# A change to a kernel

A Trainium2 kernel in raw Bass. Each change is traced through the code before it is run; then its result is given, and at the end why.

## The inputs

From the reference program:

~~~python
kernel_name = 'mk_gnn_resnorm_d4_gnn_r32_d0b686'
~~~

The reference program's inputs, by name, type and shape:

~~~text
x: float32 [3125, 256]
src: int32 [50000]
dst: int32 [50000]
edge_attr_3: float32 [50000, 3]
edge_weight: float32 [50000]
L0_gnn_weight: float32 [512, 256]
L0_gnn_bias: float32 [256]
L1_gnn_W: float32 [256, 256]
L1_gnn_a_src: float32 [8, 32]
L1_gnn_a_dst: float32 [8, 32]
L1_gnn_edge_W: float32 [256, 3]
L1_gnn_edge_b: float32 [256]
L1_gnn_bias: float32 [256]
L2_gnn_W_gcn: float32 [256, 64]
L2_gnn_b_gcn: float32 [64]
L2_gnn_g0: float32 [64]
L2_gnn_beta0: float32 [64]
L2_gnn_W1: float32 [64, 256]
L2_gnn_a_src1: float32 [4, 64]
L2_gnn_a_dst1: float32 [4, 64]
L2_gnn_b1: float32 [256]
L2_gnn_g1: float32 [256]
L2_gnn_beta1: float32 [256]
L2_gnn_W2: float32 [256, 256]
L2_gnn_a_src2: float32 [4, 64]
L2_gnn_a_dst2: float32 [4, 64]
L2_gnn_b2: float32 [256]
L2_gnn_g2: float32 [256]
L2_gnn_beta2: float32 [256]
L3_gnn_l0_w1: float32 [256, 256]
L3_gnn_l0_b1: float32 [256]
L3_gnn_l0_g1: float32 [256]
L3_gnn_l0_be1: float32 [256]
L3_gnn_l0_w2: float32 [256, 256]
L3_gnn_l0_b2: float32 [256]
L3_gnn_l0_g2: float32 [256]
L3_gnn_l0_be2: float32 [256]
L3_gnn_l1_w1: float32 [256, 256]
L3_gnn_l1_b1: float32 [256]
L3_gnn_l1_g1: float32 [256]
L3_gnn_l1_be1: float32 [256]
L3_gnn_l1_w2: float32 [256, 256]
L3_gnn_l1_b2: float32 [256]
L3_gnn_l1_g2: float32 [256]
L3_gnn_l1_be2: float32 [256]
L3_gnn_l2_w1: float32 [256, 256]
L3_gnn_l2_b1: float32 [256]
L3_gnn_l2_g1: float32 [256]
L3_gnn_l2_be1: float32 [256]
L3_gnn_l2_w2: float32 [256, 256]
L3_gnn_l2_b2: float32 [256]
~~~

## The kernel

This version passes the check below. Parts that the changes do not touch are left out, as marked.

~~~python
from contextlib import ExitStack
import concourse.bass as bass
from concourse import mybir
P = 128
N = 3125
NT = 25
NP = NT * P
E = 50000
ET = 392
EB, EQ = 4, 98
S = ET + NT - 1
SB, SQ = 4, 104
UN, HU = 16, 8
RS = 96
RING = [0, 1, 2, 3, 4, 7]
CW = 512
# ... lines 17 to 22 left out
HOLD, GRP = 8, 5
# ... lines 24 to 29 left out
D = 256
GW = 272
# ... lines 32 to 38 left out
L0K = S // L0H
QU = 4
AK = 2 * 32 + 3 * 4
TRASH = NP
NACC = 4
# ... lines 44 to 57 left out
def build(nc, a):
    with ExitStack() as ctx:
        def sb(name, shape, dt=F32):
            return ctx.enter_context(nc.sbuf_tensor(name, shape, dt))
# ... lines 62 to 65 left out
        shared_sb = sb("shared_sb", [P, 5 * HU * GW])
        slots = shared_sb[:, 0:2 * L0H * GW].rearrange("p (u w) -> p u w", u=2 * L0H)
        cols = shared_sb[:, UN * GW:UN * GW + 2 * NP].rearrange("p (c n) -> p c n", c=2)
        resid_sb = sb("resid_sb", [P, 3 * HU * GW])
        resid = resid_sb[:, 0:NT * D].rearrange("p (t d) -> p t d", t=NT)
        eight = lambda buf, j: buf[:, j * HU * GW:(j + 1) * HU * GW].rearrange("p (u w) -> p u w", u=HU)
        accum = sb("accum", [P, NT, GW])
        score_sb = sb("score_sb", [P, NT * GW + 2 * S * 8])
        hrows = score_sb[:, 0:NT * GW].rearrange("p (t w) -> p t w", t=NT)
        accum_t = accum[:, :, :].rearrange("p t w -> p (t w)")[:, 0:2 * NP].rearrange("p (c n) -> p c n", c=2)
        early_sb = sb("early_sb", [P, HU * GW])
        of_resid, of_shared, of_h, of_early = [[eight(buf, j) for j in range(n)] for buf, n in ((resid_sb, 3), (shared_sb, 5), (score_sb, 3), (early_sb, 1))]
# ... lines 78 to 80 left out
        def place(g, i, h):
            return h + (3 if g == 0 else 6) if i is LAPS else h
        alpha = score_sb[:, NT * GW:NT * GW + S * 8].rearrange("p (s h) -> p s h", s=S)
        peak = score_sb[:, NT * GW + S * 8:NT * GW + 2 * S * 8].rearrange("p (s h) -> p s h", s=S)
        counts = sb("counts", [P, S], F16)
        carry_d = sb("carry_d", [EQ, NC])
        src_x = sb("src_x", [P, S], I32)
        src_xf, adj_xf, adj_f, ew_x = [early_sb[:, j * S:(j + 1) * S] for j in range(4)]
        adj_x = adj_xf.bitcast(I32)
        lo_w = sb("lo_w", [P, 2, 2, P], BF16)
        lo_hot = sb("lo_hot", [P, UN // QU, P], BF16)
        not_lo = sb("not_lo", [P, QU, NT], BF16)
# ... lines 93 to 99 stand in the diff
        with_first = sb("with_first", [SQ, SB, P])
        with_last = sb("with_last", [SQ, SB, P])
        carry_ok = sb("carry_ok", [8, S + 1])
        through_f = sb("through_f", [8, S])
        through_r = sb("through_r", [8, S])
        iota = sb("iota", [P, CW])
        iota_p = sb("iota_p", [P, 1])
        iota_m = sb("iota_m", [P, 1])
        ident = sb("ident", [P, P])
        before = sb("before", [P, P])
        ones = sb("ones", [P, P])
        idx_a = sb("idx_a", [P, RS], I32)
# ... lines 112 to 114 left out
        weights = sb("weights", [P, 4, GW])
        rows = sb("rows", [P, len(ROWS), D])
        vecs = sb("vecs", [P, len(COLS), 2])
        stats = sb("stats", [P, NT, 8])
        mv = sb("mv", [P, NT, 2])
        bnst = sb("bnst", [P, 2, len(BN_CHUNKS), 6])
        bnmv = sb("bnmv", [P, 2, 2])
        bnsc = sb("bnsc", [P, 2, 4])
        attr_w = sb("attr_w", [AK, D])
        attr_wb = sb("attr_wb", [AK, D], BF16)
        carry_c = sb("carry_c", [SQ, SB, 8])
        te_last_i = sb("te_last_i", [EQ, EB, 1], I32)
# ... lines 127 to 133 stand in the diff
        apart = flat_p[:, 2176:2176 + 2 * QU * P].rearrange("p (h e) -> p h e", h=2)
        hot_t = flat_o[:, 0:2 * QU * P].rearrange("p (h e) -> p h e", h=2)
        hot_k = flat_s[:, 1024:1024 + 2 * QU * P].bitcast(BF16).rearrange("p (h n e) -> p h n e", h=2, n=2)
        enc = accum[:, 0:16, 0:D]
        segs = accum[0:SQ, :, :].rearrange("p t w -> p (t w)")[:, 0:8 * SB * P].rearrange("p (h b e) -> p h b e", h=8, b=SB)
        flat_a = accum[:, :, :].rearrange("p t w -> p (t w)")
        flat_h = score_sb[:, 0:NT * GW]
        wide = flat_a[:, 16 * GW:16 * GW + UN * P].bitcast(BF16).rearrange("p (q n e) -> p q n e", q=UN // QU, n=2)
        src_b = flat_a[:, 0:152].bitcast(BF16)[:, 0:3 * 4 * NT].rearrange("p (m h t) -> p m h t", m=3, h=4)
        dst_b = flat_a[:, 152:152 + NT * 12].bitcast(BF16).rearrange("p (t m h) -> p t m h", t=NT, m=3)
        src_b8 = flat_a[:, 6400:6400 + 3 * 8 * NT // 2].bitcast(BF16).rearrange("p (m n) -> p m n", m=3)
        src_r8 = flat_p[:, 0:8 * NT]
        hot_b = flat_a[:, 1024:1024 + 2 * UN // QU * QU * P].bitcast(BF16).rearrange("p (q n e) -> p q n e", q=2 * UN // QU, n=2)
        src_r = flat_a[:, 456:456 + 4 * NT].rearrange("p (h t) -> p h t", h=4)
        dst_r = flat_a[:, 556:556 + NT * 8].rearrange("p (t h) -> p t h", t=NT)
        flat_c = shared_sb[:, UN * GW:UN * GW + 2 * NP]
# ... lines 150 to 153 left out
        hi_b = flat_a[0:SQ, 0:256].bitcast(BF16).rearrange("p (b e) -> p b e", b=SB)
        drow_b = flat_a[0:SQ, 256:512].bitcast(BF16).rearrange("p (b e) -> p b e", b=SB)
        hi_i = flat_a[0:SQ, 512:1024].rearrange("p (b e) -> p b e", b=SB).bitcast(I32)
        ew_g = flat_a[0:SQ, 1024:1536].rearrange("p (b e) -> p b e", b=SB)
        srow_i = flat_c[0:SQ, 2048:2560].rearrange("p (b e) -> p b e", b=SB).bitcast(I32)
        attr_g = flat_c[0:SQ, 2560:4608].rearrange("p (b e) -> p b e", b=SB)
        attr_b = flat_a[0:SQ, 3072:3072 + SB * 6 * P].bitcast(BF16).rearrange("p (b m e) -> p b m e", b=SB, m=3)
        mask_t = flat_c[0:EQ, 4608:4608 + EB * S].rearrange("p (b s) -> p b s", b=EB)
        tmp = flat_a[:, 0:2048]
        first_keys, last_keys = flat_o[0:8, 1024:1024 + S], flat_o[0:8, 1440:1440 + S]
        carry, carry2 = flat_a[0:8, 4352:4352 + S + 2], flat_a[0:8, 4800:4800 + S]
        edge_keys = flat_c[0:SQ, 6272:6272 + 2 * SB * 8].rearrange("p (n b e) -> p n b e", n=2, b=SB)
        neigh_t = flat_a[:, 0:NT * D].rearrange("p (t c n) -> p t c n", t=NT, c=DC)
        l0 = resid[:, :, :].rearrange("p t d -> p (t d)")
        wide0 = flat_a[:, 2048:2560].bitcast(BF16).rearrange("p (h e) -> p h e", h=2)
        hot_t0 = flat_o[:, 0:1024].rearrange("p (h e) -> p h e", h=2)
        wide_src = flat_a[:, 3072:3072 + 2 * L0H * P].rearrange("p (h e) -> p h e", h=2)
# ... lines 171 to 177 left out
        flat_k = score_sb[:, NT * GW:NT * GW + 2 * S * 8]
        def edge_rows(j):
            return flat_k[0:EQ, j * EB * P:(j + 1) * EB * P].rearrange("p (b e) -> p b e", b=EB)
        adj_d, adj_s, adj_c, adj_p, adj_n = [edge_rows(j).bitcast(I32) for j in range(5)]
        adj_row, adj_m, adj_t = edge_rows(5), edge_rows(6), edge_rows(7)
        prev_i = flat_k[0:EQ, 8 * EB * P:8 * EB * P + 1].bitcast(I32)
        prev_f = flat_k[0:EQ, 8 * EB * P + EB:8 * EB * P + EB + 1]
        carry_j = flat_k[0:EQ, 8 * EB * P + 2 * EB:8 * EB * P + 2 * EB + 1]
        no_key = flat_k[0:S - ET, 9 * EB * P:9 * EB * P + P]
        lo_rows = flat_k[0:SQ, 5216:5472].bitcast(BF16).rearrange("p (b e) -> p b e", b=SB)
        lo_rows_i = flat_k[0:SQ, 5472:5984].rearrange("p (b e) -> p b e", b=SB).bitcast(I32)
        counted_f = flat_k[:, 4800:4800 + S]
# ... lines 190 to 197 stand in the diff
        peak_n = score_sb[:, NT * GW + S * 8:NT * GW + S * 8 + NT * 8].rearrange("p (t h) -> p t h", t=NT)
        src_ht = small[:, :, :].rearrange("p t h -> p (t h)").rearrange("p (h t) -> p h t", h=8)
        node_s = hrows[:, :, D:D + 16]
        flat_al = score_sb[:, NT * GW:NT * GW + S * 8]
        flat_pk = score_sb[:, NT * GW + S * 8:NT * GW + 2 * S * 8]
        h_gcn = flat_al[:, 0:NT * 3 * 32].bitcast(BF16).rearrange("p (t m d) -> p t m d", t=NT, m=3)
        rest_gcn = flat_pk[:, 0:NT * 64].rearrange("p (t d) -> p t d", t=NT)
        c_gcn = flat_pk[:, 1600:1600 + 2 * 64].rearrange("p (k d) -> p k d", k=2)
        cb_gcn = flat_pk[0:EQ, 1856:1856 + 3 * 32].bitcast(BF16).rearrange("p (m d) -> p m d", m=3)
        folded = flat_pk[:, 2496:2496 + 2 * D].rearrange("p (c d) -> p c d", c=2)
        crest_gcn = flat_pk[0:EQ, 2240:2240 + 64]
        h_gin = shared_sb[:, 0:NT * 3 * D // 2].bitcast(BF16).rearrange("p (t m d) -> p t m d", t=NT, m=3)
        c_gin = shared_sb[:, NT * 3 * D // 2:NT * 3 * D // 2 + 2 * EQ].rearrange("p (c w) -> p c w", c=2)
        cb_gin = score_sb[0:EQ, 10240:10240 + 3 * D // 2].bitcast(BF16).rearrange("p (m d) -> p m d", m=3)
        rest_gin = score_sb[:, 11776:11776 + 4 * D].rearrange("p (r d) -> p r d", r=4)
        ps = ctx.enter_context(nc.psum_tensor("ps", [P, 8, 512], F32))
# ... lines 214 to 223 left out
        t_neigh = [dram(f"t_neigh{k}", (NP + P, D)) for k in range(NACC)]
        t_attr = dram("t_attr", (S, 12 * P), BF16)
        gath = [sem(f"gath{c}") for c in range(NACC)]
        wide_in = [sem(f"wide_in{q}") for q in range(UN // QU)]
        lo_in = [sem(f"lo_in{h}") for h in range(2)]
        src_in = [sem(f"src_in{h}") for h in range(2)]
        wide0_in = [sem(f"wide0_in{h}") for h in range(2)]
        hot_in = wide_in + src_in + wide0_in
        hot_kept = [sem(f"hot_kept{h}") for h in range(2)]
        idx_ready = sem("idx_ready")
        msg_ready = sem("msg_ready")
        oh_ready = sem("oh_ready")
        step_mm = sem("step_mm")
        step_acc = sem("step_acc")
        w_ready = sem("w_ready")
        dv = sem("dv")
# ... lines 240 to 245 stand in the diff
            return [(n + end, c) for n, c in names]
        def by_layer(name, *counts):
            return [(f"{name}{k}", c) for k, c in enumerate(counts)]
        turns = [(n, NT) for n in ("x2", "gcnt", "gatt1", "gatt2", "l2r", "x3", "gint0", "gint1")]
        dense = ("gcn", "gin0", "gin1", "gin2")
        parts = [(f"{c}{n}", 1 if c else (5 if n == "gcn" else NT)) for n in dense for c in ("", "c")]
        products = [(n, NT) for n in ("gcn", "gat1", "gat2", "gin_last")]
        gin = [(n, 2 * len(NODE_CHUNKS)) for n in ("gin_mm1_0", "gin_mm2_0", "gin_mm1_1", "gin_mm2_1", "gin_mm1_2")]
        norms = [(n, 1) for n in ("gcn", "gat1", "gat2", "gin0a", "gin0b", "gin1a", "gin1b", "gin2a")]
        rooted = [("ln0", NG), ("deg", 1), ("ln1", NG)] + [(n, 1) for n in ("bn_gcn", "bn_gat1", "bn_gat2")] + [("ln2", NC)] + [(n, 1) for n in ("bn_gin0a", "bn_gin0b",
                                   "bn_gin1a", "bn_gin1b", "bn_gin2a")] + [("ln3", NG)]
# ... lines 257 to 278 left out
        def done(name):
            if name not in stage:
                stage[name] = (sem("s_" + name), 0)
            return stage[name][0]
        def count(name, n):
            return done(name), stage[name][1] + n
# ... lines 285 to 287 left out
        counts_at = [16 * (L0K if u < NACC else 0) + 16 * ((EDGES_T - u + 2 * NACC - 1) // (2 * NACC)) for u in range(2 * NACC)]
        def written(j):
            u = j % (2 * NACC)
            return (moved + gath)[u], 16 * (L0K if u < NACC else 0) + 16 * (j // (2 * NACC) + 1)
        def landed(g, i, c):
            return gath[c % NACC], counts_at[NACC + c % NACC] + 16 * GU * (S // (NACC * GU) * g + RS // (NACC * GU) * i + c // NACC + 1)
# ... lines 294 to 315 left out
        def _(sp):
# ... lines 317 to 341 left out
            def on_each(t, first, n):
                return t[bass.ds(first, n), :].rearrange("s e -> (s e)").unsqueeze(0).to_broadcast([P, n * P])
            sp.wait_ge(*count("key_out", 32))
            with sp.Fori(0, L0IT) as i:
                for q in range(L0N):
# ... lines 347 to 349 left out
                    sp.sem_inc(done("sp_go"), 1)
                    sp.dma_start(wide0[:, h, :], on_each(t_drel, i * L0U + q * L0H, L0H)).then_inc(wide0_in[h], 16)
                    sp.dma_start(wide_src[:, h, :], on_each(t_src, i * L0U + q * L0H, L0H)).then_inc(src_in[h], 16)
                    sp.wait_ge(*count("counted", k + 1))
                    sp.wait_ge(*count("key_used", k + 1))
                    sp.sem_inc(done("sp_go"), 1)
                    sp.dma_start(wide_key[:, h, :], on_each(t_key, i * L0U + q * L0H, L0H)).then_inc(key_in[h], 16)
            sp.wait_ge(*count("l0_scat_all", 1))
            for name, n in (("l0_pre", L0K + 2), ("l0_msg", L0K + 2), ("l0_sidx", L0K), ("counted", L0K + 2), ("key_eq", L0K + 1)):
                sp.wait_ge(*count(name, n))
            for g in range(NG):
                if g >= 2:
                    sp.wait_ge(*count("l0_summed", g - 1))
                if g == 2:
# ... lines 364 to 370 stand in the diff
                sp.wait_ge(*(count("node_mm", product_at["l0", NT - 1] + 1), count("gcnt_ev", NT), count("gat_in2", NC))[k])
                if k == 1:
                    for h in range(2):
                        sp.wait_ge(hot_kept[h], 16 * (S // QU // 2) + 16)
                def load_lo(i, h):
                    sp.wait_ge(*count("lo_hot", (2 * (S // UN) + 1) * k + 2 * i + h + 1))
                    sp.sem_inc(done("sp_go"), 1)
                    sp.dma_start(lo_w[:, h, :, :], t_lo[bass.ds(i * (UN // QU) + 2 * h, 2), :, :].rearrange("k p e -> p k e")).then_inc(lo_in[h], 16)
                sp.wait_ge(*count("lo_out", 16 * (S // UN + 1)))
                load_lo(0, 0)
                load_lo(0, 1)
                if k > 0:
                    def fetch_hot(i, q, first=False):
                        if not first:
                            sp.wait_ge(*count("dst_mm", S // QU * k + 8 * i + q - 5))
                        sp.sem_inc(done("sp_go"), 1)
                        sp.dma_start(hot_b[:, q, :, :].rearrange("p n e -> p (n e)"),
                                     t_hot[bass.ds(8 * i + q, 1), :, :].rearrange("a p e -> p (a e)")).then_inc(hot_in[q], 16)
                    for q in range(8):
                        fetch_hot(0, q, first=True)
# ... lines 391 to 399 left out
                def keep(i, q):
                    sp.wait_ge(*count("hot_k", 4 * i + q + 2))
                    sp.sem_inc(done("sp_go"), 1)
                    sp.dma_start(t_hot[bass.ds(4 * i + q, 1), :, :].rearrange("a p e -> p (a e)"),
                                 hot_k[:, q % 2, :, :].rearrange("p n e -> p (n e)")).then_inc(hot_kept[q % 2], 16)
                def fetch(i, q):
                    sp.wait_ge(*count("hot_s", 4 * i + q + 1))
                    sp.sem_inc(done("sp_go"), 1)
                    for j, t in enumerate((t_hi, t_drel)):
                        sp.dma_start(wide[:, q, j, :], on_each(t, i * UN + q * QU, QU)).then_inc(wide_in[q], 16)
                def fetch_attr(i, q):
                    sp.wait_ge(*count("attr_clear", 1))
# ... lines 412 to 434 stand in the diff
            def ring_in(into, lap, first, last):
                for j in range(first, last):
                    at = lap * NC * GRP + j
                    n, g = (j % 2, j // 2) if into == "gin" and j < 2 * GRP else (j // GRP, j % GRP)
                    if at >= HOLD:
                        sp.wait_ge(adj_used, at - HOLD + 1)
                    put(ring[into][:, at % HOLD, :, :].rearrange("p c w -> p (c w)"), adj_view[SEQ[n], g], adj_in[at % HOLD])
            def own_rows(k):
                sp.wait_ge(step_mm, RS + k * S + (LAPS - 1) * RS + 3 * HU)
                put(hrows[:, 0:3 * HU, 0:D], table[k][0:3 * HU * P, :].rearrange("(t p) d -> p t d", p=P), done("h_back"))
            score_rows(0)
            sp.wait_ge(*count("l1_ev", NT))
            put(weights[:, 2:4, 0:64], a["L2_gnn_W_gcn"].rearrange("(c p) n -> p c n", p=P), done("ld_gcn"))
            for u in range(NACC):
# ... lines 449 to 451 left out
            for u in range(NACC):
                sp.wait_ge(gath[u], counts_at[NACC + u] + 16 * GU * (S // (NACC * GU)))
# ... lines 454 to 478 left out
            for g in range(NG):
                first, last = GRP * g, min(GRP * g + GRP, whole)
                sp.wait_ge(*count("norm3", g + 1))
                put(a["out"][first * P:last * P, :].rearrange("(t p) d -> p t d", p=P), resid[:, first:last, :], done("out"))
# ... lines 483 to 485 left out
        def _(pool):
            pool.memset(prev_i, -1).then_inc(done("carry_set"), 1)
            pool.memset(flat_a[:, 6400:6400 + D], 0.0).then_inc(done("zeroed"), 1)
# ... lines 489 to 492 left out
            for b in range(SB):
                at = bass.IndirectOffsetOnAxis(ap=te_i[:, b:b + 1], axis=0)
# ... lines 495 to 498 left out
            pool.sem_inc(done("hot_s"), UN // QU)
            def l0_scatter(k, q, first=False):
                pool.wait_ge(*count("l0_evac", k + 3))
                pool.wait_ge(*count("l0_sidx", k + 1))
                for u in range(L0H):
                    if not first:
                        pool.wait_ge(moved[u], 16 * k)
                    pool.sem_inc(done("l0_prev" if u == L0H - 1 else "pool_go"), 1)
                    pool.indirect_dma_start(t_neigh[u], bass.IndirectOffsetOnAxis(ap=idx_b[:, q * L0H + u:q * L0H + u + 1], axis=0),
                                            msg[:, q * L0H + u, :], None, compute_op=ALU.add).then_inc(moved[u], 16)
            pool.sem_inc(done("l0_prev"), 3)
            pool.wait_ge(*count("zero_tab", 16 * NACC))
            l0_scatter(0, 0, first=True)
# ... lines 512 to 516 left out
            for u in range(L0H):
                pool.wait_ge(moved[u], 16 * L0K)
            pool.sem_inc(done("l0_scat_all"), 1)
            def adjacency():
                pool.wait_ge(*count("adj_zero", 16 * NT))
                pool.wait_ge(*count("counts", 1))
                for j in range(EDGES_T):
                    if j >= 2 * NACC:
                        pool.wait_ge(*written(j - 2 * NACC))
                    pool.indirect_dma_start(t_adj, bass.IndirectOffsetOnAxis(ap=adj_x[:, j:j + 1], axis=0), counts[:, j:j + 1],
                                            None).then_inc((moved + gath)[j % (2 * NACC)], 16)
            def carry_ends(name, ready):
                pool.wait_ge(*ready)
                for i, n in enumerate(SEQ):
                    if i >= 2:
                        pool.wait_ge(*count("agg_mm_" + name, i - 1))
                    pool.sem_inc(done("pool_go"), 1)
                    pool.tensor_scalar(ends_at[0:EQ, i % 2, :], iota[0:EQ, :], carry_d[:, n:n + 1], None, ALU.is_equal).then_inc(done("ends_" + name), 1)
            def gathers(g, tab, w, ready, n):
                def four(i, c, first=False):
                    if c >= 2:
                        pool.wait_ge(*landed(g, i, c - 2))
                    elif not first:
                        pool.wait_ge(*landed(g, i - 1, RS // GU + c - 2))
                    pool.sem_inc(done("pool_go"), 1)
                    at = place(g, i, c // 2)
                    for u in range(c % 2 * GU, c % 2 * GU + GU):
                        pool.indirect_dma_start(around[g][at][:, u, 0:w], None, tab, bass.IndirectOffsetOnAxis(ap=idx_a[:, at * HU + u:at * HU + u + 1], axis=0)
                                                ).then_inc(gath[c % NACC], 16)
                def into(i, h, first=False):
                    pool.wait_ge(idx_ready, (S // HU) * g + (RS // HU) * i + h + 1)
                    pool.sem_inc(done("pool_go"), 1)
                    four(i, 2 * h, first)
                    four(i, 2 * h + 1, first)
# ... lines 551 to 556 left out
                for h in range(RS // HU):
                    if g == 0 and h == 8:
                        looked_up()
                    into(0, h, first=(g == 0 and h == 0))
                with pool.Fori(1, LAPS) as i:
                    for h in range(RS // HU):
                        into(i, h)
                for h in range(LEFT):
                    into(LAPS, h)
            adjacency()
            for u in range(2 * NACC):
                pool.wait_ge((moved + gath)[u], counts_at[u])
            pool.memset(early_sb[:, :].rearrange("p (u w) -> p u w", w=GW)[:, :, D + 8:D + 9], 1.0).then_inc(done("early_one"), 1)
            gathers(0, table[0], D, "table0", 16)
            carry_ends("gcn", (step_mm, RS + S))
            for k in (1, 2):
                gathers(k, table[k], D, f"table{k}", 16)
            for l in range(3):
                carry_ends(f"gin{l}", (step_mm, RS + 3 * S) if l == 0 else count(f"agg_mm_gin{l - 1}", NC))
        @block.tensor
# ... lines 577 to 583 stand in the diff
            tn_regs = [pe.alloc_register(f"pe_tn{u}") for u in range(UN)]
            def tiles_of(first, n):
                pe.load(tn_regs[0:n], tn_i[0:1, bass.ds(first, n)])
                return [pe.snap(r, min_val=0, max_val=NT - 1) for r in tn_regs[0:n]]
            def turn(name, f_in, src, bank, ready, tiles=range(NT)):
                for t in tiles:
                    pe.wait_ge(*ready(t))
                    if t >= 4:
                        pe.wait_ge(*count(name + "_ev", t - 3))
                    for c in range(max(1, f_in // P)):
                        w = min(f_in, P)
                        last = pe.transpose(ps[0:w, bank + t % 4, c * P:c * P + P], src(t, c), ident[:, :])
# ... lines 596 to 619 left out
            def l0_x(k, h):
# ... lines 621 to 623 left out
                for u in range(L0H):
                    mm = pe.matmul(ps[:, 2 * h + u // 2, (u % 2) * D:(u % 2) * D + D], hot_t0[:, h, u * P:(u + 1) * P],
                                   hrows[:, bass.ds(at[u], 1), 0:D], start=True, stop=True)
# ... lines 627 to 644 left out
            for q in range(L0N):
                l0_quarter(L0K - L0N + q, q if q < L0N - 1 else L0N + 1)
            def product(kind, t, parts):
# ... lines 648 to 650 left out
                for j, (lhs, rhs) in enumerate(parts):
                    mm = pe.matmul(ps[:, 4 + n % 4, 0:GW if kind == "l1" else D], lhs, rhs, start=(j == 0), stop=(j == len(parts) - 1))
# ... lines 653 to 660 left out
            def first_layer_nodes():
                pe.wait_ge(*count("l0_evac", L0K + 2))
                pe.wait_ge(*count("l0_msg", L0K + 2))
# ... lines 664 to 667 left out
                for g in range(NG + 2):
                    if g < NG:
                        now = range(GRP * g, GRP * g + GRP)
                        pe.wait_ge(*count("l0_summed", g + 1))
                        for t in now:
                            turned_tile("l0", t, flat_a[:, t * D:(t + 1) * D])
# ... lines 674 to 676 left out
                    if g >= 2:
# ... lines 678 to 682 left out
                        for t in now:
                            pe.wait_ge(*count("node_turn_ev", turn_at["l1", t] + 1))
                            product("l1", t, [(cols[:, c, t * P:(t + 1) * P], weights[:, c, 0:GW]) for c in range(DC)])
                pe.wait_ge(*count("l1_ev", NT))
            first_layer_nodes()
            def node_rows(name, chunks, p, w, ready, tiles=range(NT)):
                for t in tiles:
                    pe.wait_ge(*ready(t))
                    if t >= 4:
                        pe.wait_ge(*count(name + "_ev", t - 3))
                    for j, c in enumerate(chunks):
                        mm = pe.matmul(ps[:, 4 + t % 4, 0:w], cols[0:p, j, t * P:(t + 1) * P], weights[0:p, c, 0:w],
# ... lines 695 to 701 stand in the diff
                ahead = 2 if k == 0 else 1
                def sixteen_steps(i, half):
                    at = tiles_at(i * UN)
# ... lines 705 to 714 stand in the diff
                        pe.wait_ge(*count("lo_hot", 2 + (2 * (S // UN) + 1) * k + 2 * i + q // 2 + 1))
                        for b in range(2 if k == 0 else 1):
                            to = slice(2 * b, 2 * b + 2) if k == 0 else slice(0, QU)
                            n_to = 2 if k == 0 else QU
                            pe.matmul(ps[:, b if k == 0 else q % 2, 0:n_to * NT * H], lo_hot[:, q, :],
                                      not_lo[:, to, :].unsqueeze(2).to_broadcast([P, n_to, H, NT]), start=True, stop=False)
                        if k == 0:
                            pe.wait_ge(*count("hot_k", n + 2))
                        else:
                            pe.wait_ge(hot_in[4 * half + q], 32 * (S // UN) + 16 * (S // UN // 2) * (k - 1) + 8 * (i - half) + 16)
                        for j in range(QU):
                            out = ps[:, j // 2, (j % 2) * NT * H:(j % 2 + 1) * NT * H] if k == 0 else ps[:, q % 2, j * NT * H:(j + 1) * NT * H]
# ... lines 727 to 734 left out
                        for j in range(QU):
                            hot = hot_t[:, q % 2, j * P:(j + 1) * P] if k == 0 else hot_b[:, 4 * half + q, 1, j * P:(j + 1) * P]
                            if k == 0:
                                mm = pe.matmul(ps[:, 4 + j, 0:GW], hot, hrows[:, bass.ds(at[q * QU + j], 1), :], start=True, stop=True)
                            else:
                                mm = pe.matmul(ps[:, 2 + q % 2, 24 * j:24 * j + 24], hot, dst_b[:, bass.ds(at[q * QU + j], 1), :, :],
# ... lines 741 to 876 left out
            for k in (1, 2):
                pe.wait_ge(*count(f"ld_gat{k}", 16))
                pe.wait_ge(*count(f"folded{k}", 1))
                node_rows(f"gat{k}", (0,) if k == 1 else (2, 3), 64 if k == 1 else P, GW, lambda t: count(f"gat_in{k}", t // CT + 1))
# ... lines 881 to 917 left out
        def _(act):
            act.sem_inc(done("l0_evac"), 2)
            act.sem_inc(done("enc_done"), 2)
            act.sem_inc(done("hot_k"), 1)
            for h in range(2):
                act.sem_inc(hot_kept[h], 16)
            act.wait_ge(*count("zeroed", 1))
            no_sums = flat_a[:, 6400:6400 + D].unsqueeze(1).to_broadcast([P, NT + 1, D])
            for k in range(NACC):
# ... lines 927 to 930 left out
            def l0_evac(i, q):
# ... lines 932 to 936 left out
                act.wait_ge(key_in[h], 8 * (k - h) + 16)
                act.wait_ge(*count("key_eq", k + 1))
                at = [bass.ds(i * L0U + q * L0H + 2 + u, 1) for u in range(2)]
# ... lines 940 to 946 left out
            act.sem_inc(done("key_eq"), 1)
            act.sem_inc(done("key_used"), 2)
            nothing = flat_a[:, 6400:6400 + CW // 2].bitcast(F16).unsqueeze(1).to_broadcast([P, NC, CW])
            by_source = t_adj.rearrange("(n p c w) o -> p n c (w o)", n=NC, p=P, c=NT)
            by_steps = t_lo.rearrange("n (j r) e -> (n j) r e", j=QU)
            def spread_lo(i):
                act.dma_start(by_steps[bass.ds(i * UN, UN)], t_lo1[bass.ds(i * UN, UN), :].unsqueeze(1).to_broadcast([UN, P // QU, P])
# ... lines 954 to 956 left out
            with act.Fori(0, NT) as i:
                spread_lo(i)
                act.dma_start(by_source[:, :, bass.ds(i, 1), :].rearrange("p n c w -> p n (c w)"), nothing).then_inc(done("adj_zero"), 16)
# ... lines 960 to 976 left out
                                   scale=1.0 if scale is None else scale(t)).then_inc(done(name + "_ev"), 1)
            def encoded():
                with act.Fori(0, S // UN) as i:
                    for q in range(UN // QU):
                        n = 4 * i + q
                        act.wait_ge(wide_in[q], 32 * (i + 1))
                        act.wait_ge(*count("dst_mm", n + 1))
                        act.wait_ge(*count("hot_s", n + UN // QU))
                        act.wait_ge(*count("hot_k", n + 1))
                        act.activation(apart[:, :, :], wide[:, q, :, :], ACT.Abs, bias=iota_m[:, :]).then_inc(done("apart"), 1)
                        act.wait_ge(*count("apart", n + 1))
                        act.wait_ge(hot_kept[q % 2], 8 * (4 * i + q - q % 2) + 16)
# ... lines 989 to 995 stand in the diff
                at = place(g, i, h)
                act.activation(idx_a[:, at * HU:at * HU + HU], src_x[:, bass.ds(i * RS + h * HU, HU)], ACT.Copy).then_inc(idx_ready, 1)
            def first_indices(g):
                if g > 0:
                    act.wait_ge(step_mm, RS + S * g)
                for h in range(RS // HU):
                    index(g, 0, h)
            def one_hot(g, i, h):
                step, turn = RS * i + HU * h, (S // HU) * g + (RS // HU) * i + h
                pair = slice(h % 2 * HU, h % 2 * HU + HU)
                for u in range(HU):
                    last = act.activation(onehot[:, h % 2 * HU + u, :], iota[:, 0:P], ACT.Abs, bias=drel[:, bass.ds(step + u, 1)], scale=-1.0)
# ... lines 1008 to 1010 left out
            def edge_weights(g, i, h):
                now = bass.ds(RS * i + HU * h, HU)
# ... lines 1013 to 1019 left out
            def clear_sums(k, H):
                act.wait_ge(*count(f"lrelu{k}", 1))
                act.wait_ge(*count("adj_zero", 16 * NT))
                act.memzero(flat_a[:, H * SB * P:4352])
                act.memzero(flat_a[:, 5216:NT * GW])
# ... lines 1025 to 1069 left out
            def first_layer_nodes():
                for g in range(NG + 2):
# ... lines 1072 to 1078 left out
                    if g >= 2:
# ... lines 1080 to 1086 left out
                        for t in now:
                            n = product_at["l1", t]
                            act.wait_ge(*count("node_mm", n + 1))
                            act.activation(hrows[:, t, 0:GW], ps[:, 4 + n % 4, 0:GW], ACT.Copy).then_inc(done("l1_ev"), 1)
# ... lines 1091 to 1142 left out
            for k in (1, 2):
                if k == 1:
                    rows_out("gat1", GW)
# ... lines 1146 to 1162 left out
                for j in range(NC + 2):
# ... lines 1164 to 1167 left out
                    if j >= 2 and k == 1:
                        rows_out("gat2", GW, tiles=range(CT * j - 2 * CT, min(CT * j - CT, NT)))
# ... lines 1170 to 1219 left out
        def _(dve):
            chain = [0]
            def link(ins):
                chain[0] += 1
                ins.then_inc(dv, 1)
                dve.wait_ge(dv, chain[0])
            dve.sem_inc(step_acc, len(RING))
            for name, n in (("src_used", 2), ("dst_used", 2), ("l0_eq", 2), ("l0_msg", 2), ("l0_hot", 2), ("counted", 2), ("lo_hot", 2), ("sc_dv", 2)):
                dve.sem_inc(done(name), n)
            tn_regs = [dve.alloc_register(f"tn{u}") for u in range(HU)]
# ... lines 1230 to 1239 left out
            link(dve.tensor_copy(flat_o[:, 2:3], step_i))
            link(dve.tensor_scalar(in_step, iota[:, 0:QU], flat_o[:, 2:3], BIG, ALU.is_equal, ALU.mult))
            link(dve.tensor_scalar(at_lo, iota[:, 0:NT], lane_t[:, :], 1.0, ALU.is_equal, ALU.subtract))
            link(dve.tensor_tensor(not_lo[:, :, :], in_step.unsqueeze(2).to_broadcast([P, QU, NT]),
                                   at_lo.unsqueeze(1).to_broadcast([P, QU, NT]), ALU.mult))
            dve.wait_ge(*count("ld_last", 16))
            link(dve.tensor_scalar(te_last_i[:, :, :], te_last_i[:, :, :], 7, None, ALU.logical_shift_right))
            link(dve.tensor_copy(te_last[:, :], te_last_i[:, :, 0]))
            for b in range(EB):
                link(dve.tensor_scalar(te_last[:, b:b + 1], te_last[:, b:b + 1], iota_p[0:EQ, :], float(EQ * b + 1), ALU.add, ALU.add))
                dve.tensor_scalar(mask_t[:, b, :], iota[0:EQ, 0:S], te_last[:, b:b + 1], None, ALU.is_ge).then_inc(done("step_mask"), 1)
# ... lines 1251 to 1257 stand in the diff
            dve.wait_ge(*count("ld_adj", 16 * 3))
            link(dve.tensor_copy(prev_f, prev_i))
            link(dve.tensor_copy(adj_row, adj_d))
            link(dve.tensor_scalar(carry_j, iota_p[0:EQ, :], float(CARRY), None, ALU.add))
            link(dve.tensor_scalar(adj_m, adj_row, prev_f, None, ALU.is_equal))
            link(dve.scalar_tensor_tensor(adj_t, adj_row, carry_j, adj_m, ALU.subtract, ALU.mult))
            link(dve.tensor_tensor(adj_row, adj_row, adj_t, ALU.subtract))
            link(dve.tensor_copy(adj_d, adj_row))
            link(dve.tensor_scalar(adj_n, adj_d, 9, None, ALU.logical_shift_right))
            link(dve.tensor_scalar(adj_p, adj_s, P - 1, None, ALU.bitwise_and))
            link(dve.tensor_scalar(adj_c, adj_s, 7, None, ALU.logical_shift_right))
# ... lines 1269 to 1301 left out
            link(dve.tensor_copy(attr_wb[:, :], attr_w[:, :]))
            link(dve.tensor_tensor(attr_w[:, :], attr_w[:, :], attr_wb[:, :], ALU.subtract))
            dve.tensor_copy(attr_wb[32:64, :], attr_w[32:64, :])
            link(dve.tensor_copy(attr_wb[64:AK, :], attr_w[64:AK, :]))
            link(dve.tensor_tensor(attr_w[64:AK, :], attr_w[64:AK, :], attr_wb[64:AK, :], ALU.subtract))
            link(dve.tensor_copy(attr_wb[64:AK, :], attr_w[64:AK, :]))
# ... lines 1308 to 1339 left out
            def l0_quarter(k, q, last=False):
                h = q % 2
                half = slice(h * L0H, h * L0H + L0H)
                now = bass.ds(k * L0H, L0H)
# ... lines 1344 to 1350 left out
                for u in range(0, L0H, 2):
                    two = slice(h * L0H + u, h * L0H + u + 2)
                    msgs = dve.tensor_tensor(slots[:, two, 0:D], ps[:, 2 * h + u // 2, :].rearrange("p (j d) -> p j d", j=2),
                                             ew_x[:, bass.ds(k * L0H + u, 2)].unsqueeze(2).to_broadcast([P, 2, D]), ALU.mult)
# ... lines 1355 to 1366 left out
                dve.wait_ge(key_in[h], 8 * (k - h) + 16)
                dve.wait_ge(*count("counted", k + 2))
                for u in range(2):
                    at = bass.ds(k * L0H + u, 1)
# ... lines 1371 to 1376 left out
            for q in range(L0N):
                l0_quarter(L0K - L0N + q, q, last=(q == L0N - 1))
            dve.wait_ge(*count("counted", L0K + 2))
            dve.wait_ge(*count("key_eq", L0K + 1))
# ... lines 1381 to 1434 left out
            def edge_scores(k, H):
# ... lines 1436 to 1439 left out
                def of_nodes(i, q):
                    n = 4 * (S // UN) * k + 4 * i + q
                    now = bass.ds(i * UN + q * QU, QU)
# ... lines 1443 to 1448 left out
                def of_edges(i, q):
                    n = 4 * i + q
                    now = bass.ds(i * UN + q * QU, QU)
# ... lines 1452 to 1460 left out
                    last = dve.tensor_tensor(by_head[:, :, :, 0:32], enc[:, q * QU:q * QU + QU, :].rearrange("p u (h d) -> p u h d", h=8),
# ... lines 1462 to 1485 left out
            def softmax(k, H):
# ... lines 1487 to 1495 left out
                for way in (0, 1):
# ... lines 1497 to 1508 left out
                    for h in range(H):
                        for b in range(SB):
                            last = dve.scalar_tensor_tensor(segs[:, h, b, :], same[:, b, :], carry_c[:, b, h:h + 1], segs[:, h, b, :], ALU.add, ALU.max)
# ... lines 1512 to 1524 left out
                link(dve.memset(flat_a[:, 0:H * SB * P], 0.0))
# ... lines 1526 to 1528 left out
                link(dve.memset(flat_a[:, 4352:5216], 0.0))
            def add_up(g, w, H):
# ... lines 1531 to 1539 left out
                def add(i, h):
                    step = RS * i + HU * h
                    dve.load(tn_regs, tn_i[0:1, bass.ds(step, HU)])
                    for u in range(HU):
                        at = dve.snap(tn_regs[u], min_val=0, max_val=NT - 1)
# ... lines 1545 to 1547 left out
                        to = accum[:, bass.ds(at, 1), 0:w]
                        dve.tensor_tensor(to, to, bank.unsqueeze(1), ALU.add).then_inc(step_acc, 1)
# ... lines 1550 to 1579 left out
                    last = dve.bn_aggr(bnmv[0:p, c, :], bnst[0:p, c, :, :].rearrange("p j s -> p (j s)"))
                link(last)
                dve.tensor_scalar(bnsc[0:p, 0:n_c, 2], bnmv[0:p, 0:n_c, 1], BN_EPS, None, ALU.add).then_inc(done(f"var_bn_{name}"), 1)
                dve.wait_ge(*count(f"std_bn_{name}", 1))
                link(dve.reciprocal(bnsc[0:p, 0:n_c, 2], bnsc[0:p, 0:n_c, 3]))
                gi, bi = COL[g], COL[be]
                link(dve.tensor_tensor(bnsc[0:p, 0:n_c, 0], bnsc[0:p, 0:n_c, 2], vecs[0:p, gi, 0:n_c], ALU.mult))
                link(dve.tensor_tensor(bnsc[0:p, 0:n_c, 2], bnsc[0:p, 0:n_c, 0], bnmv[0:p, 0:n_c, 0], ALU.mult))
                dve.tensor_tensor(bnsc[0:p, 0:n_c, 1], vecs[0:p, bi, 0:n_c], bnsc[0:p, 0:n_c, 2], ALU.subtract).then_inc(done(f"bnsc_{name}"), 1)
                dve.wait_ge(*count(f"bnsc_{name}", 1))
            def first_layer_nodes():
                def sums(g):
# ... lines 1592 to 1598 stand in the diff
                def added(kind, t):
                    n = product_at[kind, t]
                    dve.wait_ge(*count("node_mm", n + 1))
                    dve.tensor_tensor(resid[:, t, :], resid[:, t, :], ps[:, 4 + n % 4, 0:D], ALU.add).then_inc(done("node_sum"), 1)
                def summed(g):
                    for t in group(g):
                        added("l0", t)
                    dve.wait_ge(*count("node_sum", NT + GRP * (g + 1)))
                    spread(0, group(g))
                dve.wait_ge(*count("l0_scat_all", 1))
                dve.wait_ge(*count("l0_pre", L0K + 2))
                dve.wait_ge(*count("ld_rows", 16))
                dve.memset(attr_c[:, :, :, :], 0.0).then_inc(done("attr_clear"), 1)
# ... lines 1612 to 1635 left out
            link(dve.memset(shared_sb[:, :].rearrange("p (u w) -> p u w", w=GW)[:, :, D + 8:D + 9], 1.0))
# ... lines 1637 to 1639 left out
            link(dve.memset(resid_sb[:, :].rearrange("p (u w) -> p u w", w=GW)[:, :, D + 8:D + 9], 1.0))
            add_up(0, D + 9, 8)
            link(dve.tensor_scalar(deg[:, :, 0], accum[:, :, D + 8], 1.0, 1.0, ALU.add, ALU.max))
            dve.sem_inc(done("var_deg"), 1)
# ... lines 1644 to 1681 left out
            for k in (1, 2):
# ... lines 1683 to 1694 left out
                dve.sem_inc(done(f"self_sub{k}"), 1)
# ... lines 1696 to 1738 left out
            for l in range(3):
# ... lines 1740 to 1745 left out
                for i, n in enumerate(SEQ):
                    w = P if i == 0 else CW
                    to = accum_t[:, :, n * CW:n * CW + w]
                    if i == 0:
                        link(dve.tensor_tensor(to, to, ps[:, 0:2, 0:w], ALU.add))
                    at = 6 if i == 0 else 2 * (i % 3)
                    dve.wait_ge(*count(f"agg_mm_gin{l}", i + 1))
                    dve.tensor_tensor(to, to, ps[:, at:at + 2, 0:w], ALU.add).then_inc(done(f"agg_ev_gin{l}"), 1)
# ... lines 1754 to 1767 left out
def kernel(**inputs):
# ... lines 1769 to 1784 left out
    arrays["attr_w"] = np.zeros((AK, D), np.float32)
# ... lines 1786 to 1809 left out
~~~

## The check

Each version is built for the chip and then run in the instruction-level simulator with its race detector on. The run must end, and the outputs must be finite and agree with the reference within bounds. A version can fail by a data race, a semaphore race, a deadlock, NaN or inf, wrong values, a read of memory that it has not written, or a refusal by the build. The simulator fills memory that was never written with NaN and refuses most reads of bytes that still belong to an earlier tile.

## Change 1, to the kernel above

~~~diff
--- before.py
+++ after.py
@@ -93,7 +93,6 @@
         lane_t = sb("lane_t", [P, 1])
         drel = sb("drel", [P, S])
         tn_i = sb("tn_i", [P, S], I32)
-        tn_b = sb("tn_b", [1, S], mybir.dt.uint8)
         te_i = sb("te_i", [SQ, SB], I32)
         reset_f = sb("reset_f", [SQ, SB, P])
         reset_r = sb("reset_r", [SQ, SB, P])
@@ -127,7 +126,7 @@
         te_last = sb("te_last", [EQ, EB])
         flat_s = shared_sb[:, 0:UN * GW]
         flat_o = onehot[:, :, :].rearrange("p u w -> p (u w)")
-        attr_c = flat_s[0:AK, 0:QU * P].bitcast(BF16).rearrange("p (h k e) -> p h k e", h=2, k=QU)
+        attr_c = flat_s[0:AK, 0:2 * QU * P].bitcast(BF16).rearrange("p (h k e) -> p h k e", h=4, k=QU)
         MIX = D // 8 + 2
         flat_p = score_sb[:, NT * GW + S * 8:NT * GW + 2 * S * 8]
         mixed = flat_p[:, 0:2 * QU * 8 * MIX].rearrange("p (r u w) -> p r u w", r=2, u=QU * 8)
@@ -190,8 +189,10 @@
         wide_key = shared_sb[:, 2176:2176 + 2 * L0H * P].rearrange("p (h e) -> p h e", h=2)
         key_eq = shared_sb[:, 3200:3200 + L0H * L0H * P // 2].bitcast(BF16).rearrange("p (u e) -> p u e", u=L0H)
         key_gap = flat_a[:, 4224:4224 + 2 * L0H * P].rearrange("p (u e) -> p u e", u=2)
-        group_in = [score_sb[:, NT * GW:NT * GW + 3 * GRP * D], shared_sb[:, 512:512 + 3 * GRP * D], shared_sb[:, UN * GW:UN * GW + 3 * GRP * D]]
-        group_in = [group_in[g].rearrange("p (k w) -> p k w", k=NACC - 1) for g in (0, 1, 2, 0, 1)]
+        apart_in = [[score_sb[:, NT * GW + k * GRP * D:NT * GW + (k + 1) * GRP * D] for k in range(3)],
+                    [shared_sb[:, 1024 + k * GRP * D:1024 + (k + 1) * GRP * D] for k in range(2)] + [flat_k[:, 5216:5216 + GRP * D]],
+                    [shared_sb[:, UN * GW + k * GRP * D:UN * GW + (k + 1) * GRP * D] for k in range(3)]]
+        group_in = [apart_in[g] for g in (0, 1, 2, 0, 1)]
         ring = {"gcn": shared_sb[:, 0:HOLD * GRP * CW // 2].bitcast(F16).rearrange("p (r c w) -> p r c w", r=HOLD, c=GRP),
                 "gin": score_sb[:, 0:HOLD * GRP * CW // 2].bitcast(F16).rearrange("p (r c w) -> p r c w", r=HOLD, c=GRP)}
         ends_at = onehot[:, :, :].rearrange("p u w -> p (u w)").bitcast(BF16)[:, 0:2 * CW].rearrange("p (r w) -> p r w", r=2)
@@ -240,6 +241,7 @@
         moved = [sem(f"moved{k}") for k in range(NACC)]
         attr_in = [sem(f"attr_in{h}") for h in range(2)]
         key_in = [sem(f"key_in{h}") for h in range(2)]
+        in_four, so_far = attr_in + key_in, [0, 0, 16 * (L0K // 2), 16 * (L0K // 2)]
         adj_in = [sem(f"adj_in{r}") for r in range(HOLD)]
         adj_used = sem("adj_used")
         def runs(end, *names):
@@ -364,7 +366,7 @@
                     sp.wait_ge(*count("node_mm", NT))
                     put(weights[:, 0:2, 0:D], a["L1_gnn_W"].rearrange("(c p) n -> p c n", p=P), done("ld_w1"))
                 for k in range(NACC):
-                    into = flat_a[:, g * GRP * D:(g + 1) * GRP * D] if k == 0 else group_in[g][:, k - 1, :]
+                    into = flat_a[:, g * GRP * D:(g + 1) * GRP * D] if k == 0 else group_in[g][k - 1]
                     put(into.rearrange("p (t d) -> p t d", t=GRP), t_neigh[k][g * GRP * P:(g + 1) * GRP * P, :].rearrange("(t p) d -> p t d", p=P),
                         done(f"ld_neigh{g % 2}"))
             def score_rows(k):
@@ -412,23 +414,24 @@
                     sp.wait_ge(*count("enc_free", 4 * i + q + 1))
                     sp.sem_inc(done("sp_go"), 1)
                     for b in range(3):
-                        sp.dma_start(attr_c[32 * b:32 * b + 12, q % 2, :, :],
+                        sp.dma_start(attr_c[32 * b:32 * b + 12, q, :, :],
                                      t_attr.rearrange("s (r e) -> r s e", r=12)[:, bass.ds(i * UN + q * QU, QU), :]
-                                     ).then_inc(attr_in[q % 2], 16)
+                                     ).then_inc(in_four[q], 16)
                 for q in range(UN // QU):
                     fetch(0, q)
-                fetch_attr(0, 0)
+                for q in range(3):
+                    fetch_attr(0, q)
                 with sp.Fori(1, S // UN) as i:
                     for q in range(UN // QU):
+                        fetch_attr(i - 1 + (q + 3) // 4, (q + 3) % 4)
                         fetch(i, q)
                         keep(i - 1, q)
-                        fetch_attr(i - 1 + (q + 1) // 4, (q + 1) % 4)
                         if q % 2 == 1:
                             load_lo(i, q // 2)
                 for q in range(UN // QU):
+                    if q == 0:
+                        fetch_attr(S // UN - 1, 3)
                     keep(S // UN - 1, q)
-                    if q < UN // QU - 1:
-                        fetch_attr(S // UN - 1, q + 1)
                     if q == 1:
                         load_lo(S // UN, 0)
             adj_view = t_adj.rearrange("(n p g w) o -> n g p (w o)", n=NC, p=P, g=NT // GRP)
@@ -577,7 +580,7 @@
         def _(pe):
             pe.sem_inc(step_mm, RS)
             pe.sem_inc(done("l0_pre"), 2)
-            pe.sem_inc(done("enc_free"), 2)
+            pe.sem_inc(done("enc_free"), 4)
             pe.sem_inc(done("src_mm"), 2)
             pe.sem_inc(done("dst_mm"), 2)
             pe.sem_inc(done("l0_x"), 2)
@@ -695,7 +698,7 @@
                                        start=(j == 0), stop=(j == len(chunks) - 1))
                     mm.then_inc(done(name + "_mm"), 1)
             def tiles_at(first):
-                pe.load(tn_regs, tn_b[0:1, bass.ds(first, UN)])
+                pe.load(tn_regs, tn_i[0:1, bass.ds(first, UN)])
                 return [pe.snap(r, min_val=0, max_val=NT - 1) for r in tn_regs]
             def look_up(k, H):
                 pe.wait_ge(*count(f"scores{k}", 1))
@@ -705,10 +708,10 @@
                     for q in range(UN // QU):
                         n = 4 * (S // UN) * k + 4 * i + q
                         if k == 0:
-                            pe.wait_ge(attr_in[q % 2], 48 * (2 * i + q // 2 + 1))
+                            pe.wait_ge(in_four[q], so_far[q] + 48 * (i + 1))
                             pe.wait_ge(*count("enc_done", 4 * i + q + 2))
                             for j in range(QU):
-                                mm = pe.matmul(ps[:, 2 + j // 2, (j % 2) * D:(j % 2) * D + D], attr_c[:, q % 2, j, :], attr_wb[:, :],
+                                mm = pe.matmul(ps[:, 2 + j // 2, (j % 2) * D:(j % 2) * D + D], attr_c[:, q, j, :], attr_wb[:, :],
                                                start=True, stop=True)
                             mm.then_inc(done("enc_free"), 1)
                         pe.wait_ge(*count("src_used", n + ahead))
@@ -989,7 +992,7 @@
                         act.activation(hot_k[:, q % 2, :, :], apart[:, :, :], ACT.Relu, bias=ones[:, 0:1], scale=-1.0).then_inc(done("hot_k"), 1)
                         act.activation(hot_t[:, q % 2, :], apart[:, 1, :], ACT.Relu, bias=ones[:, 0:1], scale=-1.0).then_inc(done("hot_s"), 1)
                         act.wait_ge(*count("dst_used", 4 * i + q + 1))
-                        act.wait_ge(*count("enc_free", 4 * i + q + 3))
+                        act.wait_ge(*count("enc_free", 4 * i + q + 5))
                         act.activation(enc[:, q * QU:q * QU + QU, :], ps[:, 2:4, :].rearrange("p b (j d) -> p (b j) d", j=2),
                                        ACT.Relu).then_inc(done("enc_done"), 1)
             def index(g, i, h):
@@ -1251,7 +1254,6 @@
             dve.wait_ge(*count("te_ps", 1))
             dve.tensor_copy(te_i[:, :], ps[0:SQ, 1, 0:SB]).then_inc(done("te"), 1)
             link(dve.tensor_tensor(tn_i[:, :], iota[:, 0:S], ps[:, 0, 0:S], ALU.subtract))
-            link(dve.tensor_copy(tn_b[:, :], tn_i[0:1, :]))
             for b in range(SB):
                 link(dve.tensor_scalar(pre4[0:SQ, b:b + 1], ps[0:SQ, 1, b:b + 1], iota_p[0:SQ, :], float(-SQ * b), ALU.subtract, ALU.add))
             link(dve.tensor_scalar(pre4[0:SQ, :], pre4[0:SQ, :], float(P), None, ALU.mult))
@@ -1592,7 +1594,7 @@
                     to = flat_a[:, g * GRP * D:(g + 1) * GRP * D]
                     dve.wait_ge(*count(f"ld_neigh{g % 2}", 16 * NACC * (g // 2 + 1)))
                     for k in range(NACC - 1):
-                        last = dve.tensor_tensor(to, to, group_in[g][:, k, :], ALU.add)
+                        last = dve.tensor_tensor(to, to, group_in[g][k], ALU.add)
                         if k < NACC - 2:
                             link(last)
                     last.then_inc(done("l0_summed"), 1)
~~~

### Trace

1. The diff in order.
   - `tn_b` [1, S] uint8 is removed.
   - `attr_c` grows from `flat_s` columns 0:512 with h=2 to 0:1024 with h=4.
   - `group_in` becomes lists. Slot 1 moves from `shared_sb` 512:4352 to 1024:3584 plus `flat_k` 5216:6496.
   - `in_four` reuses `attr_in` and `key_in`, with bases `so_far`.
   - The SP loader indexes `group_in[g][k - 1]`.
   - `fetch_attr` writes slot q, increments `in_four[q]`, and runs three quarters ahead.
   - PE's initial `enc_free` goes from 2 to 4.
   - `tiles_at` loads from `tn_i`.
   - The PE attribute wait and operand use slot q.
   - ACT's `enc_free` wait goes from +3 to +5.
   - The DVE copy into `tn_b` goes.
   - The DVE sums index the lists.

2. Does PE's new load have a written, legal source? `link(dve.tensor_tensor(tn_i[:, :], ...))` writes every partition and is waited on through `dv`. PE already executes `pe.load(tn_regs[0:n], tn_i[0:1, bass.ds(first, n)])` in `tiles_of`, so an int32 source is an existing form. The tile numbers are 0..24 in either dtype. The printed code has no other `tn_b` reader. PE's `scores{k}` wait is separate from the removed copy. This closes.

3. Sizes of `attr_c`: 2*QU*P = 1024 words give 2048 bf16 values, and 4*4*128 = 2048. AK = 76 partitions. `hot_k` begins at column 1024 and ends at 2048, so the two touch but do not overlap. `attr_c[32 * b:32 * b + 12, q, :, :]` has shape 12 x 4 x 128, matching four source rows of 12 x 128. `dve.memset(attr_c[:, :, :, :], 0.0)` clears all four slots, including rows 12..31 and 44..63, which the 76-row matmul reads. `fetch_attr` waits for `attr_clear`.

4. Can that memset strike live l0 slots? `slots` covers 0:8*272 = 2176, if L0H is 4 as `moved[u]` over `range(L0H)` and NACC suggest. Columns 0:1024 lie in slots 0..3, all of parity 0. The old range lay in slots 0 and 1 of that same parity. DVE waits for `l0_scat_all` and `l0_pre` at L0K + 2 first. Scatters depend on the evacuated results of these quarters, so parity-0 use has ended. It cannot hit group 1 or group 4 loads either, since those now start at 1024.

5. Group buffer bounds: two pieces of 1280 from 1024 end at 3584. The third ends at `flat_k` 6496, and `flat_k` has 2*416*8 = 6656 columns. Slot 0 is `flat_k` 0:3840, disjoint from 5216. Slot 2 is `shared_sb` 4352:8192, unchanged. Each list item is [P, 1280], which suits the five-tile rearrange and the flat sum.

6. Who else holds `flat_k` 5216:6496? `counted_f` stops at 5216. `lo_rows` is 5216:5472 and `lo_rows_i` 5472:5984, on 104 partitions. Could group 1's load overwrite `lo_rows` before its DMA to `t_lo1` reads it? SP's explicit `lo_out` wait is in `score_rows`, after the group loads, so it does not help. `spread_lo` on ACT reads `t_lo1`, which must have been written. Before loading, SP waits for `key_eq` at L0K + 1, whose initial value ACT adds just above the definition of `spread_lo`. The wait before the spreading loop and the place of ACT's l0 loop are left out. The printed order is consistent with ACT passing the `t_lo1` wait before its l0 quarters, but does not prove it. This remains a limited uncertainty.

7. Among the later users of that range, `apart` is `flat_p` 2176:3200, which is `flat_k` 5504:6528, and `mixed` is `flat_k` 3328:5504. Both overlap the new buffer. Group 4 is its last use. ACT's write of `apart` waits for `wide_in[q]`, and SP issues `fetch` only after `score_rows(0)` waits for the last l0 product. That product follows PE's `l0_summed` wait for group 4, so sums have read the buffer. DVE writes `mixed` for edges whose enc data comes later still. Group 4's load waits for `l0_summed` 3, past group 1's sum at 2. These close.

8. Semaphore bases. With L0H = 4, L0K = 104 and each `key_in[h]` ends at 16*52 = 832, the stated `so_far`. The l0 wait agrees: k=103, h=1 gives 8*102+16 = 832. Might an l0 waiter still be on `key_in`? Both ACT and DVE wait on it. SP waits for `counted` 106 (DVE initialises it by 2) and `key_eq` 105 (ACT initialises it by 1), the full completion counts of both quarter streams, before any attribute fetch. A late l0 wait cannot see attribute increments.

9. Attribute waits: three DMAs give 48. Quarter 0 waits for 48 on `attr_in[0]`; i=12, q=2 waits for 832+624 = 1456; i=25, q=3 waits for 832+1248 = 2080. The Trainium skill's DMA page warns that transfers sharing a semaphore can fill each other's counts. Here the wait takes the complete total of all three. The next round of slot q waits for PE to finish quarter n-4: `enc_free` n+1, less 4 initial, is n-3 increments. PE passed its wait before those matmuls, so rounds never mix, and the slot has been read.

10. ACT waits for `enc_free` 4i+q+5. Subtracting 4 leaves n+1, meaning quarter n's matmuls are complete before `ps[:, 2:4]` is read. PE's `enc_done` n+2 still protects banks 2 and 3 from the next quarter.

11. SP coverage and order. The prologue gives attributes 0, 1, 2. i=1 gives (0,3), (1,0), (1,1), (1,2). i=12 gives (11,3), (12,0), (12,1), (12,2). i=25 gives (24,3), then (25,0) to (25,2); the epilogue gives (25,3). All 104 occur once.

12. Can the earlier attribute wait block SP? At position n=4i+q it fetches attribute n-1, needing PE's encoding of n-5. That attribute was issued at n-4. PE first finishes n-6, whose hot inputs were fetched at n-6 and whose lo half was loaded in its own iteration. ACT at n-6 needs `keep` up to n-8, while SP has issued up to n-5. `fetch` n then needs ACT's `hot_s` of n-4, and ACT's prior encoding of n-5 needs attribute n-5, already issued. The final wait of 104 needs quarter 99, also supplied. No cycle is found.

13. Could gathers reach the enlarged `attr_c` early? `of_shared[0]` covers columns 0:2176, which already contains old `attr_c` and `hot_k`. Guard lines are partly left out. The last old slot was read by quarter 103, as is the last new one, so the needed final point does not move. The `shared_sb` ones memset likewise follows the score phase in DVE's stream.

14. The counts, sizes and slot lifetimes agree. The omitted stage table could reserve counts for `enc_free`, but nothing printed places it there. The riskiest access is group 1's load over `flat_k` 5216:6496. Its later overlap closes through `score_rows(0)`'s `node_mm` wait, and its earlier one most likely through ACT's l0 completion. The forecast is a pass.

Verdict before the run: it passes the check (chance of passing: 85 in 100).

### Result

The version passed the check.

## Why change 1 passed

A near version failed with a data race:

~~~text
RaceCondition: Single-core race (core 0)
WRITE(shared_sb) without proper synchronization with prior op WRITE(shared_sb) which is DVE instruction #1251, but this WRITE is only synchronized with DVE instructions through #1249. The current op is SDMA packets on HWDGE queue of SP (qSPDynamicHW) engines 0,1,2,3,4,5,6,7,8,9,10,11,12,13,14,15 (#334 on engine 0).
Prior Instruction I-21665 : DVE Memset wait:S[s_ld_rows]>=16 out=[dt.uint32@shared_sb_set:[[10880, 76], [1, 1024]]] mode=Const constant=0  update:S[s_attr_clear]++1
[cut]
~~~

From that version to this one:

~~~diff
--- before.py
+++ after.py
@@ -190,6 +190,8 @@
         key_eq = shared_sb[:, 3200:3200 + L0H * L0H * P // 2].bitcast(BF16).rearrange("p (u e) -> p u e", u=L0H)
         key_gap = flat_a[:, 4224:4224 + 2 * L0H * P].rearrange("p (u e) -> p u e", u=2)
-        group_in = [score_sb[:, NT * GW:NT * GW + 3 * GRP * D], shared_sb[:, 512:512 + 3 * GRP * D], shared_sb[:, UN * GW:UN * GW + 3 * GRP * D]]
-        group_in = [group_in[g].rearrange("p (k w) -> p k w", k=NACC - 1) for g in (0, 1, 2, 0, 1)]
+        apart_in = [[score_sb[:, NT * GW + k * GRP * D:NT * GW + (k + 1) * GRP * D] for k in range(3)],
+                    [shared_sb[:, 1024 + k * GRP * D:1024 + (k + 1) * GRP * D] for k in range(2)] + [flat_k[:, 5216:5216 + GRP * D]],
+                    [shared_sb[:, UN * GW + k * GRP * D:UN * GW + (k + 1) * GRP * D] for k in range(3)]]
+        group_in = [apart_in[g] for g in (0, 1, 2, 0, 1)]
         ring = {"gcn": shared_sb[:, 0:HOLD * GRP * CW // 2].bitcast(F16).rearrange("p (r c w) -> p r c w", r=HOLD, c=GRP),
                 "gin": score_sb[:, 0:HOLD * GRP * CW // 2].bitcast(F16).rearrange("p (r c w) -> p r c w", r=HOLD, c=GRP)}
@@ -365,5 +367,5 @@
                     put(weights[:, 0:2, 0:D], a["L1_gnn_W"].rearrange("(c p) n -> p c n", p=P), done("ld_w1"))
                 for k in range(NACC):
-                    into = flat_a[:, g * GRP * D:(g + 1) * GRP * D] if k == 0 else group_in[g][:, k - 1, :]
+                    into = flat_a[:, g * GRP * D:(g + 1) * GRP * D] if k == 0 else group_in[g][k - 1]
                     put(into.rearrange("p (t d) -> p t d", t=GRP), t_neigh[k][g * GRP * P:(g + 1) * GRP * P, :].rearrange("(t p) d -> p t d", p=P),
                         done(f"ld_neigh{g % 2}"))
@@ -1593,5 +1595,5 @@
                     dve.wait_ge(*count(f"ld_neigh{g % 2}", 16 * NACC * (g // 2 + 1)))
                     for k in range(NACC - 1):
-                        last = dve.tensor_tensor(to, to, group_in[g][:, k, :], ALU.add)
+                        last = dve.tensor_tensor(to, to, group_in[g][k], ALU.add)
                         if k < NACC - 2:
                             link(last)
~~~

The easiest place to break is the clear of the doubled `attr_c`. `dve.memset(attr_c[:, :, :, :], 0.0)` now covers `shared_sb` columns 0:1024 instead of 0:512. SP does not wait for `attr_clear` before the group loads. For g = 1 even `l0_summed` is not waited on, because of `if g >= 2`. Both engines proceed on `l0_scat_all` and `l0_pre`, so only separate addresses keep them apart. The line that does this is `shared_sb[:, 1024 + k * GRP * D:1024 + (k + 1) * GRP * D]`, with the third piece moved to `flat_k` 5216:6496.

The near version kept `shared_sb[:, 512:512 + 3 * GRP * D]`. Its message names the DVE memset with `[[10880, 76], [1, 1024]]`, which is columns 0:1024 on 76 partitions, and a later SP queue write. The write's range is not printed. It is likely group 1's k = 1 load, at 512:1792, overlapping at 512:1024. Group 4 waits for `l0_summed` 3, which DVE signals after the memset, and `fetch_attr` waits for `attr_clear`. In the earlier passing kernel the clear ended at 512, exactly where the group buffer began.

The deciding rule comes from the message: two writes to the same bytes need an order. The disjoint ranges come from the code.

The trace in hindsight. The forecast was right. Step 4 decided it: "those now start at 1024" is the separation the near run lacks, though step 14 ranks the `flat_k` piece as the riskier access. Recounted: 1024 + 2560 = 3584, 5216 + 1280 = 6496, the last `key_in` count 832, and attribute waits 1456 and 2080 all hold. Step 6 rested on left-out ACT lines for the `lo_rows` overlap, step 13 on left-out gather guards, and step 14 on the omitted stage table. The pass settles these doubts for the simulator only; a chip run is not run.

To carry over. When a buffer carved from a shared allocation is enlarged, compare its new range, including its clearing memset, with every neighbouring view that another queue writes, and look for a wait between them; views that merely touched before may have had none.
